# A change to a kernel

A Trainium2 kernel in Tile for eight cores. Each change is traced through the code before it is run; then its result is given, and at the end why.

## The inputs

From the reference program:

~~~python
kernel_name = 'mk_decoder_postln_d1_seqx_r8_f05ee3'
~~~

The reference program's inputs, by name, type and shape, before any split over the cores:

~~~text
x: bfloat16 [8, 128, 256]
ctx_2048: bfloat16 [8, 128, 256]
L0_attn_ln_g: bfloat16 [256]
L0_attn_ln_b: bfloat16 [256]
L0_attn_Wq: bfloat16 [256, 256]
L0_attn_bq: bfloat16 [256]
L0_attn_Wk: bfloat16 [256, 256]
L0_attn_bk: bfloat16 [256]
L0_attn_Wv: bfloat16 [256, 256]
L0_attn_bv: bfloat16 [256]
L0_attn_Wo: bfloat16 [256, 256]
L0_attn_bo: bfloat16 [256]
L0_xattn_ssm_kernel: bfloat16 [16, 256]
L0_xattn_D: bfloat16 [16]
L0_ffn_W_q: bfloat16 [256, 128]
L0_ffn_keys: bfloat16 [2, 64, 64]
L0_ffn_down_embed: bfloat16 [512, 256]
L0_ffn_up_embed: bfloat16 [512, 256]
L0_ffn_gate_w: bfloat16 [256, 1024]
L0_ffn_up_w: bfloat16 [256, 1024]
L0_ffn_down_w: bfloat16 [1024, 256]
~~~

## The kernel

This version passes the check below.

~~~python
import concourse.bass as bass
from concourse import mybir
from concourse.replica_groups import get_dma_mask_from_physical, logical_to_physical_core_id
BF = mybir.dt.bfloat16
F32 = mybir.dt.float32
ALU = mybir.AluOpType
ACT = mybir.ActivationFunctionType
AX = mybir.AxisListType
POOL = mybir.EngineType.Pool
SP = mybir.EngineType.SP
EPS = 1e-5
NEG = -1e30
BIG = 3e38
GROUP = [list(range(8))]
EIGHT = ('hbm', 'core_b', 'core_a')
BITS = tuple({"core_a": 2, "core_b": 1, "hbm": 0}[a] for a in EIGHT)
LN_EXP = "natural_log_exp_and_others"
SILU = "silu_and_others"
def input_shard_spec():
    return {
        "x": (EIGHT, None, None),
        "ctx_2048": (EIGHT, None, None),
        "L0_ffn_keys": (EIGHT[0], None, None),
    }
STORES = ((4,), (1, 3), (5, 6, 7), (2,))
def _bits(mask):
    return bin(mask).count("1")
def _batch(rank):
    return sum(((rank >> k) & 1) << (2 - j) for j, k in enumerate(BITS))
def _rank(batch):
    return sum(((batch >> (2 - j)) & 1) << k for j, k in enumerate(BITS))
def _phys(base, rank):
    return logical_to_physical_core_id(base + rank)
def kernel(tc, ins, outs):
    nc = tc.nc
    out = outs[0]
    ins = {k: v[:] for k, v in ins.items()}
    with (
        tc.sbuf_pool(name="sb", bufs=1) as sb,
        tc.tile_pool(name="dr", bufs=1, space=bass.MemoryType.DRAM) as dr,
        tc.psum_pool(name="ps", bufs=1) as ps,
    ):
        rcv = sb.tile([128, 2, 72], F32, name="rcv")
        gat = [sb.tile([128, len(g), 256], BF, name="gat%d" % k) for k, g in enumerate(STORES)]
        with tc.collective(replica_groups=GROUP, shared_outs=[rcv[:]] + [g[:] for g in gat], sems=1 + len(STORES)) as cc:
            with tc.manual_schedule():
                _body(tc, nc, ins, out, sb, dr, ps, rcv, gat, cc)
def _body(tc, nc, ins, out, sb, dr, ps, rcv, gat, cc):
    V, A, P, T, S = nc.vector, nc.scalar, nc.gpsimd, nc.tensor, nc.sync
    def bank(k, shape=(128, 512), dt=F32, name=None):
        return ps.tile(list(shape), dt, tag="b%d" % k, bufs=1, name=name)
    def mm(o, l, r, start, stop):
        T.matmul(o, lhsT=l, rhs=r, start=start, stop=stop, skip_group_check=True)
    def new(shape, dt, name):
        return sb.tile(list(shape), dt, name=name)
    def row(ap):
        return ap.rearrange("(o d) -> o d", o=1)
    A.preload_act_table_set(LN_EXP)
    x = new([128, 256], BF, "x")
    S.dma_start(out=x[:], in_=ins["x"][0])
    ctx = new([128, 256], BF, "ctx")
    S.dma_start(out=ctx[:], in_=ins["ctx_2048"][0])
    kpad = new([16, 384], BF, "kpad")
    V.memset(kpad[:], 0.0)
    S.dma_start(out=kpad[:, 128:384], in_=ins["L0_xattn_ssm_kernel"])
    brow = new([128, 2, 256], BF, "brow")
    V.memset(brow[:], 0.0)
    cols = new([128, 3, 2], BF, "cols")
    def column(eng, k, key):
        with nc.allow_non_contiguous_dma(reason="tiny vectors"):
            eng.dma_start(out=cols[:, k], in_=ins["L0_attn_" + key].rearrange("(c p) -> p c", p=128))
    def weight(name, n, key):
        t = new([128, 2, n], BF, name)
        S.dma_start(out=t[:], in_=ins[key].rearrange("(c p) n -> p c n", p=128))
        return t
    def rows(name, n, key):
        t = new([128, n, 256], BF, name)
        S.dma_start(out=t[:], in_=ins[key].rearrange("(c p) n -> p c n", p=128))
        return t
    column(S, 0, "ln_g")
    column(S, 1, "ln_b")
    wq = weight("wq", 256, "L0_attn_Wq")
    wk = weight("wk", 256, "L0_attn_Wk")
    S.dma_start(out=brow[0:1, 1], in_=row(ins["L0_attn_bk"]))
    wv = weight("wv", 256, "L0_attn_Wv")
    vec = new([1, 256], BF, "vec")
    S.dma_start(out=vec[:], in_=row(ins["L0_attn_bv"]))
    wo = new([128, 2, 256], BF, "wo")
    for c in range(2):
        S.dma_start(out=wo[:, c], in_=ins["L0_attn_Wo"].rearrange("(b i r) n -> i b r n", i=2, r=64)[c])
    column(S, 2, "bo")
    wr = weight("wr", 128, "L0_ffn_W_q")
    de = rows("de", 4, "L0_ffn_down_embed")
    kdram = dr.tile([16, 384], BF, name="kdram")
    toep = [new([128, 8, 256], BF, "toep%d" % g) for g in range(2)]
    kd = kdram[:]
    def toeplitz(g):
        S.dma_start(
            out=toep[g][:],
            in_=bass.AP(tensor=kd.tensor, offset=kd.offset + 1 + g * 8 * 384, ap=[[1, 128], [384, 8], [1, 256]]),
        )
    ident = new([128, 128], BF, "ident")
    V.memset(ident[:], 1.0)
    cmq = new([128, 128], BF, "cmq")
    V.memset(cmq[:], 0.0)
    warm = new([128, 512], BF, "warm")
    V.memset(warm[:], 0.0)
    cmk = new([128, 128], BF, "cmk")
    V.memset(cmk[:], BIG)
    ones = new([128, 128], BF, "ones")
    V.memset(ones[:], 1.0)
    eps_t = new([128, 1], F32, "eps_t")
    V.memset(eps_t[:], EPS)
    P.affine_select(out=ident[:], in_=ident[:], pattern=[[-1, 128]], compare_op=ALU.is_equal, fill=0.0, base=0, channel_multiplier=1)
    P.affine_select(out=cmq[:], in_=cmq[:], pattern=[[-1, 128]], compare_op=ALU.is_ge, fill=NEG, base=0, channel_multiplier=1)
    dvec = new([16, 1], BF, "dvec")
    P.dma_start(out=dvec[:], in_=ins["L0_xattn_D"].rearrange("(p o) -> p o", o=1))
    P.dma_start(out=brow[0:1, 0], in_=row(ins["L0_attn_bq"]))
    perm = new([128, 128], BF, "perm")
    P.tensor_copy(perm.rearrange("p (i h) -> p i h", h=16), ident.rearrange("p (h i) -> p i h", i=8))
    P.affine_select(out=cmk[:], in_=cmk[:], pattern=[[1, 128]], compare_op=ALU.is_ge, fill=0.0, base=0, channel_multiplier=-1)
    P.tensor_tensor(kpad[:, 128:129], kpad[:, 128:129], dvec[:], ALU.add)
    P.dma_start(out=kdram[:], in_=kpad[:])
    def ln_scale(st, n):
        mv = new([128, 2], F32, "mv" + n)
        V.bn_aggr(out=mv[:], in_=st)
        lg = new([128, 1], F32, "lg" + n)
        A.activation(out=lg[:], in_=mv[:, 1:2], func=ACT.Ln, bias=eps_t[:], scale=1.0)
        rs = new([128, 1], F32, "rs" + n)
        A.activation(out=rs[:], in_=lg[:], func=ACT.Exp, scale=-0.5)
        return mv, rs
    def sub_mean(dst, src, mv):
        V.tensor_scalar(out=dst, in0=src, scalar1=mv[:, 0:1], scalar2=None, op0=ALU.subtract)
    def times(eng, dst, src, s):
        eng.tensor_scalar(out=dst, in0=src, scalar1=s, scalar2=None, op0=ALU.mult)
    def causal_bias(t):
        mm(t[:], ident[:], cmq[:].rearrange("p (o k) -> p o k", o=1).broadcast_to([128, 4, 128]), True, False)
    def keep_warm(t, n):
        mm(t, warm[:, 0:128], warm[:, 0:n], False, False)
    warm_ps = bank(5, name="warm_ps")
    for k in range(2):
        mm(warm_ps[:], warm[:, 0:128], warm[:], True, True)
    st0 = new([128, 6], F32, "st0")
    V.bn_stats(out=st0[:], in_=x[:])
    mv0, rs0 = ln_scale(st0[:], "0")
    xc = new([128, 256], BF, "xc")
    sub_mean(xc[:], x[:], mv0)
    ctxr = new([128, 2, 128], BF, "ctxr")
    cx = ctx[:]
    V.tensor_copy(ctxr[:], bass.AP(tensor=cx.tensor, offset=cx.offset + 127, ap=[list(cx.ap[0]), [128, 2], [-1, 128]]))
    dg0 = new([128, 128], BF, "dg0")
    times(V, dg0[:], ident[:], rs0[:])
    s_t = [bank(i, name="s%d" % i) for i in range(4)]
    for i in range(4):
        causal_bias(s_t[i])
    xt_ps = [bank(k, (128, 128), name="xt_ps%d" % k) for k in (4, 6)]
    for c in range(2):
        mm(xt_ps[c][:], xc[:, c * 128:(c + 1) * 128], dg0[:], True, True)
    kc_ps = bank(7, (128, 2, 128), name="kc_ps")
    for m in range(2):
        mm(kc_ps[:, m], ctxr[:, m], perm[:], m == 0, m == 1)
    keep_warm(s_t[3][:, 0:256], 256)
    sel4 = new([128, 4], F32, "sel4")
    V.tensor_reduce(out=sel4[:], in_=ident.rearrange("p (i r) -> p r i", i=4)[:, 0:4, :], axis=AX.X, op=ALU.max)
    colf = new([128, 2, 2], F32, "colf")
    V.tensor_copy(colf[:], cols[:, 0:2])
    xt = new([128, 2, 128], BF, "xt")
    V.tensor_scalar(out=xt[:, 0], in0=xt_ps[0][:], scalar1=colf[:, 0, 0:1], scalar2=colf[:, 1, 0:1], op0=ALU.mult, op1=ALU.add)
    A.activation(out=xt[:, 1], in_=xt_ps[1][:], func=ACT.Identity, scale=colf[:, 0, 1:2], bias=colf[:, 1, 1:2])
    pm = new([128, 2], F32, "pm")
    V.tensor_reduce(out=pm[:], in_=ident.rearrange("p (i a d) -> p a i d", i=4, a=2), axis=AX.XY, op=ALU.max)
    vaug = new([128, 16, 17], BF, "vaug")
    V.memset(vaug[:], 1.0)
    nmx = new([128, 4, 32], BF, "nmx")
    V.memset(nmx[:], 0.0)
    kct = new([128, 2, 8, 16], BF, "kct")
    A.copy(kct[:], kc_ps.rearrange("p m (i h) -> p m i h", h=16))
    toeplitz(0)
    toeplitz(1)
    q_ps = [bank(k, (128, 128), name="q_ps%d" % k) for k in (5, 6)]
    k_ps = [bank(k, (128, 128), name="k_ps%d" % k) for k in (4, 7)]
    for j, (w, t) in enumerate(((wq, q_ps), (wk, k_ps))):
        for b in range(2):
            f = slice(b * 128, (b + 1) * 128)
            for c in range(2):
                mm(t[b][:], w[:, c, f], xt[:, c], c == 0, False)
            mm(t[b][:], brow[:, j, f], ones[:], False, True)
    qm = new([128, 2, 2, 128], BF, "qm")
    kt = new([128, 2, 128], BF, "kt")
    keep_warm(s_t[0][:], 512)
    for par in range(2):
        A.activation(out=qm[:, par, 0], in_=q_ps[0][:], func=ACT.Copy, scale=pm[:, par:par + 1])
        times(V, qm[:, par, 1], q_ps[1][:], pm[:, par:par + 1])
    A.copy(kt[:, 0], k_ps[0][:])
    V.tensor_copy(kt[:, 1], k_ps[1][:])
    rmat = new([128, 128], BF, "rmat")
    V.memset(rmat[:], 0.0)
    nj = new([128, 128], BF, "nj")
    V.memset(nj[:], -1.0 / 256)
    keyz = new([128, 2, 64], BF, "keyz")
    V.memset(keyz[:], 0.0)
    cen = new([128, 128], BF, "cen")
    V.tensor_scalar(out=cen[:], in0=ident[:], scalar1=-1.0 / 256, scalar2=None, op0=ALU.add)
    for hf in range(2):
        S.dma_start(out=keyz[hf * 64:(hf + 1) * 64, hf], in_=ins["L0_ffn_keys"][0])
    wu = weight("wu", 1024, "L0_ffn_up_w")
    wg = weight("wg", 1024, "L0_ffn_gate_w")
    wd = rows("wd", 8, "L0_ffn_down_w")
    ue = rows("ue", 4, "L0_ffn_up_embed")
    pick = new([128, 4, 128], BF, "pick")
    A.copy(pick[:], sel4[:].rearrange("p (j o) -> p j o", o=1).broadcast_to([128, 4, 128]))
    def rg(i):
        return slice(32 * i, 32 * i + 32)
    for b in range(2):
        for par in range(2):
            for i in range(4):
                j = 2 * b + par
                mm(s_t[i][:, j * 128:(j + 1) * 128], qm[rg(i), par, b], kt[rg(i), b], False, j == 3)
    v_ps = bank(5, (128, 256), name="v_ps")
    for c in range(2):
        mm(v_ps[:], xt[:, c], wv[:, c], c == 0, False)
    mm(v_ps[:], ones[0:1], vec[:], False, True)
    mean_wo = new([128, 2], F32, "mean_wo")
    scrap = new([128, 256], BF, "scrap")
    def row_mean(c):
        A.activation(out=scrap[:], in_=wo[:, c], func=ACT.Copy, scale=1.0 / 256, accum_out=mean_wo[:, c:c + 1])
    row_mean(0)
    A.copy(vaug[:, :, 0:16], v_ps.rearrange("p (h d) -> p h d", d=16))
    row_mean(1)
    st_t = {i: bank(4 + i, name="st%d" % i) for i in range(4)}
    def scores_t(order):
        for b in range(2):
            for i in order:
                mm(st_t[i][:, b * 256:(b + 1) * 256], kt[rg(i), b], qm[rg(i), :, b], b == 0, False)
    scores_t((0, 2, 3))
    scores_t((1,))
    pt = new([128, 4, 4, 128], BF, "pt")
    nmt = new([128, 128], BF, "nmt")
    def row_max(i):
        V.tensor_reduce(out=nmx[:, i, 0:4], in_=s_t[i].rearrange("p (j k) -> p j k", j=4), axis=AX.X, op=ALU.max, negate=True)
    nm_ps = {}
    def max_t(i):
        nm_ps[i] = bank(i, (128, 128), name="nm%d" % i)
        mm(nm_ps[i][rg(i)], nmx[:, i], ident[:], True, True)
    def max_evac(eng, i):
        eng(nmt[rg(i)], nm_ps[i][rg(i)])
    def sub_max(i):
        for j in range(4):
            mm(st_t[i][:, j * 128:(j + 1) * 128], pick[rg(i), j], nmt[rg(i)], False, j == 3)
    def expo(i):
        A.activation(out=pt[:, i].rearrange("p j q -> p (j q)"), in_=st_t[i][:], func=ACT.Exp, scale=0.25)
    def causal(i):
        V.tensor_tensor(pt[:, i], pt[:, i], cmk[:].rearrange("p (o q) -> p o q", o=1).broadcast_to([128, 4, 128]), ALU.min)
    av_ps, avn = {}, {}
    avt = new([128, 2, 128], BF, "avt")
    at_ps = {}
    def values(i):
        c = i // 2
        if i % 2 == 0:
            av_ps[c] = bank(1 + c, (128, 2, 2, 2, 17), name="av%d" % c)
        for j in range(4):
            mm(av_ps[c][:, j // 2, i % 2, j % 2], pt[:, i, j], vaug[:, 8 * (j // 2) + 2 * i + j % 2], True, True)
    rz = {}
    def inverse(c):
        rz[c] = new([128, 8], F32, "rz%d" % c)
        V.reciprocal(rz[c][:], av_ps[c].rearrange("p b i a e -> p (b i a) e")[:, :, 16])
    def average(c):
        avv = av_ps[c].rearrange("p b i a e -> p (b i a) e")
        avn[c] = new([128, 8, 16], BF, "avn%d" % c)
        V.tensor_tensor(avn[c][:], avv[:, :, 0:16], rz[c][:].rearrange("p (h o) -> p h o", o=1).broadcast_to([128, 8, 16]), ALU.mult)
    def turn(c):
        at_ps[c] = bank((3, 1)[c], (128, 128), BF, name="at%d" % c)
        T.transpose(at_ps[c][:], avn[c].rearrange("p h d -> p (h d)"), ident[:])
    kv = new([128, 2, 8, 8, 16], BF, "kv")
    cv = new([128, 2, 8, 2, 8, 8], BF, "cv")
    cv_ps = {}
    for m in range(2):
        P.tensor_tensor(
            kv[:, m],
            kct[:, m].rearrange("p i (o h) -> p i o h", o=1).broadcast_to([128, 8, 8, 16]),
            kct[:, m].rearrange("p (o j) h -> p o j h", o=1).broadcast_to([128, 8, 8, 16]),
            ALU.mult,
        )
    woc = new([128, 2, 256], BF, "woc")
    P.tensor_tensor(woc[:], wo[:], mean_wo[:].rearrange("p (c o) -> p c o", o=1).broadcast_to([128, 2, 256]), ALU.subtract)
    perm2 = new([128, 128], BF, "perm2")
    for d in range(2):
        P.tensor_copy(perm2.rearrange("p (d i h) -> p d h i", d=2, i=8)[:, d], ident.rearrange("p (d h i) -> p d h i", d=2, i=8)[:, d])
    permt = new([128, 128], BF, "permt")
    for d in range(2):
        P.tensor_copy(permt.rearrange("p (d h i) -> p d i h", d=2, i=8)[:, d], ident.rearrange("p (d i h) -> p d i h", d=2, i=8)[:, d])
    halves = new([128, 128], BF, "halves")
    for f in range(2):
        P.tensor_copy(halves.rearrange("p (h i f) -> p f i h", f=2, i=8)[:, f], ident.rearrange("p (f i h) -> p f i h", f=2, i=8)[:, f])
    def conv(hg, ks=range(4)):
        if 0 in ks:
            cv_ps[hg] = bank(4 + hg, (128, 4, 2, 64), name="cv%d" % hg)
        tp = toep[hg // 2]
        for k in ks:
            h = 4 * hg + k
            mm(cv_ps[hg][:, k], tp[:, h % 8, 0:128], kv[:, :, :, :, h].rearrange("p m i j -> p m (i j)"), k == 0, False)
            mm(cv_ps[hg][:, k, 1], tp[:, h % 8, 128:256], kv[:, 0, :, :, h].rearrange("p i j -> p (i j)"), False, k == 3)
    def conv_evac(eng, hg):
        eng(
            cv.rearrange("p m i d j h -> p (m i) d j h")[:, :, hg // 2, :, 4 * (hg % 2):4 * (hg % 2) + 4],
            cv_ps[hg].rearrange("p h m (i j) -> p (m i) j h", i=8),
        )
    for i in range(4):
        row_max(i)
    max_t(0)
    max_evac(A.copy, 0)
    keep_warm(st_t[3][:, 0:256], 256)
    max_t(1)
    max_evac(A.copy, 1)
    sub_max(0)
    expo(0)
    sub_max(1)
    max_t(2)
    max_evac(A.copy, 2)
    expo(1)
    max_t(3)
    max_evac(V.tensor_copy, 3)
    sub_max(2)
    expo(2)
    x1_ps = bank(0, (128, 256), name="x1_ps")
    def attended(part):
        if part == 0:
            mm(x1_ps[:], ident[:], xc[:], True, False)
        elif part == 1:
            for c in range(2):
                for m in range(2):
                    mm(x1_ps[:, m * 128:m * 128 + 128], cols[:, 2, c:c + 1].broadcast_to([128, 128]), cen[:] if c == m else nj[:], False, False)
        else:
            mm(x1_ps[:], avt[:, part - 2], woc[:, part - 2], False, part == 3)
    sub_max(3)
    expo(3)
    attended(0)
    causal(0)
    causal(1)
    conv(0)
    values(0)
    conv(1)
    values(1)
    causal(2)
    causal(3)
    inverse(0)
    conv_evac(A.copy, 0)
    values(2)
    average(0)
    attended(1)
    values(3)
    conv_evac(A.copy, 1)
    conv(2)
    inverse(1)
    turn(0)
    average(1)
    V.tensor_copy(avt[:, 0], at_ps[0][:])
    conv(3, (0, 1))
    conv_evac(A.copy, 2)
    turn(1)
    V.tensor_copy(avt[:, 1], at_ps[1][:])
    conv(3, (2, 3))
    conv_evac(V.tensor_copy, 3)
    attended(2)
    attended(3)
    junk = new([128, 256], BF, "junk")
    ss1 = new([128, 1], F32, "ss1")
    lg1 = new([128, 1], F32, "lg1")
    rs1 = new([128, 1], F32, "rs1")
    A.activation(out=junk[:], in_=x1_ps[:], func=ACT.Square, accum_out=ss1[:])
    A.activation(out=lg1[:], in_=ss1[:], func=ACT.Ln, scale=1.0 / 256, bias=eps_t[:])
    A.activation(out=rs1[:], in_=lg1[:], func=ACT.Exp, scale=-0.5)
    x1c = new([128, 256], BF, "x1c")
    V.tensor_copy(x1c[:], x1_ps[:])
    perms = new([128, 128], BF, "perms")
    times(V, perms[:], perm[:], rs1[:])
    perms2 = new([128, 128], BF, "perms2")
    A.activation(out=perms2[:], in_=perm2[:], func=ACT.Copy, scale=rs1[:])
    wrt_ps = bank(4, (128, 2, 128), name="wrt_ps")
    wrt = new([128, 2, 128], BF, "wrt")
    wqk = new([128, 2, 2, 64], BF, "wqk")
    for c in range(2):
        for k in range(2):
            mm(wrt_ps[:, c], wr[:, k], cen[:] if k == c else nj[:], c == 0 and k == 0, c == 1 and k == 1)
    det = new([128, 2, 4, 128], BF, "det")
    det_ps = {}
    def turn_down(c):
        det_ps[c] = bank(5 + c, (128, 4, 128), BF, name="det_ps%d" % c)
        for b in range(4):
            T.transpose(det_ps[c][:, b], de[:, b, c * 128:(c + 1) * 128], ident[:])
    qt_ps = [bank(k, (128, 128), name="qt_ps%d" % k) for k in (1, 2)]
    for m in range(2):
        mm(qt_ps[m][:], x1c[:, m * 128:(m + 1) * 128], perms[:], True, True)
    qx = new([128, 2, 8, 16], BF, "qx")
    V.tensor_copy(qx[:, 0].rearrange("p i h -> p (i h)"), qt_ps[0][:])
    A.copy(qx[:, 1].rearrange("p i h -> p (i h)"), qt_ps[1][:])
    turn_down(0)
    x2_ps = [bank(k, (128, 128), name="x2_ps%d" % k) for k in (0, 3)]
    for m in range(2):
        mm(x2_ps[m][:], perms2[:], x1c[:, m * 128:(m + 1) * 128], True, False)
    pr = new([128, 2, 8, 2, 8, 8], BF, "pr")
    def product(eng, m, i0, i1):
        eng.tensor_tensor(
            pr[:, m, i0:i1].rearrange("p i d j h -> p (i d) j h"),
            cv[:, m, i0:i1].rearrange("p i d j h -> p (i d) j h"),
            qx[:, m, i0:i1].rearrange("p i (d o h) -> p (i d) o h", d=2, o=1).broadcast_to([128, 2 * (i1 - i0), 8, 8]),
            ALU.mult,
        )
    def collect(m, i0, i1):
        last = (7, 4)[m]
        for i in range(i0, i1):
            mm(x2_ps[m][:], pr[:, m, i].rearrange("p d j h -> p (d j h)"), ident[:], False, i == last)
    A.copy(wrt[:], wrt_ps[:])
    A.copy(det[:, 0], det_ps[0][:])
    wqk_ps = bank(7, (128, 2, 128), name="wqk_ps")
    turn_down(1)
    product(P, 1, 5, 8)
    product(V, 0, 0, 4)
    collect(0, 0, 4)
    product(V, 0, 4, 8)
    for c in range(2):
        mm(wqk_ps[:, c], wrt[:, c], keyz.rearrange("p h k -> p (h k)"), c == 0, c == 1)
    A.copy(wqk.rearrange("p c h k -> p c (h k)"), wqk_ps[:])
    collect(0, 4, 8)
    product(V, 1, 0, 5)
    x2u = new([128, 256], BF, "x2u")
    A.copy(x2u[:, 0:128], x2_ps[0][:])
    collect(1, 5, 8)
    collect(1, 0, 5)
    A.copy(x2u[:, 128:256], x2_ps[1][:])
    A.copy(det[:, 1], det_ps[1][:])
    idle_ps = bank(5, name="idle_ps")
    def idle(n):
        for k in range(n):
            mm(idle_ps[:], warm[:, 0:128], warm[:], True, True)
    st2 = new([128, 2, 6], F32, "st2")
    for m in range(2):
        V.bn_stats(out=st2[:, m], in_=x2_ps[m][:])
    tu_ps = [bank(1 + c, (128, 128), BF, name="tu_ps%d" % c) for c in range(2)]
    for c in range(2):
        T.transpose(tu_ps[c][:], x2u[:, c * 128:(c + 1) * 128], ident[:])
    tu = new([128, 2, 128], BF, "tu")
    V.tensor_copy(tu[:, 0], tu_ps[0][:])
    A.copy(tu[:, 1], tu_ps[1][:])
    r_ps = bank(6, (128, 2, 64), name="r_ps")
    for c in range(2):
        mm(r_ps.rearrange("p f k -> p (f k)"), tu[:, c], wqk[:, c].rearrange("p f k -> p (f k)"), c == 0, c == 1)
    mv2, rs2 = ln_scale(st2[:], "2")
    permts = new([128, 128], BF, "permts")
    A.activation(out=permts[:], in_=permt[:], func=ACT.Copy, scale=rs2[:])
    top = new([128, 2, 8], F32, "top")
    x2c = new([128, 256], BF, "x2c")
    sub_mean(x2c[:], x2u[:], mv2)
    raw = new([128, 2, 72], F32, "raw")
    snd = new([128, 2, 72], F32, "snd")
    for d in range(2):
        V.max(out=top[:, d], in_=r_ps[:, d])
    for f in range(2):
        V.tensor_scalar(out=raw[:, f, 8:72], in0=r_ps[:, f], scalar1=top[:, f, 0:1], scalar2=None, op0=ALU.subtract)
    P.tensor_tensor(raw[:, :, 0:8], top[:], top[:, :, 0:1].broadcast_to([128, 2, 8]), ALU.subtract)
    A.activation(out=snd[:], in_=raw[:], func=ACT.Exp, scale=rs2[:])
    A.preload_act_table_set(SILU)
    t2_ps = [bank(k, (128, 128), name="t2_ps%d" % k) for k in (0, 3)]
    for c in range(2):
        mm(t2_ps[c][:], x2c[:, c * 128:(c + 1) * 128], permts[:], True, True)
    o_ps = bank(2, (128, 256), name="o_ps")
    mm(o_ps[:], permts[:], x2c[:], True, False)
    t2 = new([128, 2, 128], BF, "t2")
    for c in range(2):
        V.tensor_copy(t2[:, c], t2_ps[c][:])
    for arm in tc.SwitchCoreId([POOL], n=128):
        c = arm.logical % 8
        base = arm.logical - c
        b = _batch(c)
        n = 16 if b < 4 else 72
        for d in sorted(range(2), key=lambda d: (_rank(2 * (b % 4) + d) ^ c) & 4, reverse=True):
            ph = _phys(base, _rank(2 * (b % 4) + d))
            for hf in range(2):
                cc.remote_dma(
                    rcv[64 * hf:64 * hf + 64, b // 4, 0:n], snd[64 * d:64 * d + 64, hf, 0:n], remote_sem=cc.sems[0], pid=ph % 8,
                    routing_id=arm.pa.rid, dma_engine_mask=get_dma_mask_from_physical(int(arm), ph),
                )
        tot = 2 * sum(_bits(get_dma_mask_from_physical(_phys(base, s), int(arm))) for s in (_rank(b // 2), _rank(4 + b // 2)))
        cc.wait_inc(cc.sems[0], tot, acquire=[rcv[:]])
    def blocks(t, w, b2, halves_first=False):
        order = [(b, c) for b in range(4) for c in range(2)]
        if halves_first:
            order.sort(key=lambda bc: bc[1])
        for k, (b, c) in enumerate(order):
            blk = 4 * b2 + b
            mm(t[:, b * 128:(b + 1) * 128], w[:, c, blk * 128:(blk + 1) * 128], t2[:, c], k == 0, k == 7)
    sg = new([128, 2, 512], BF, "sg")
    hh = new([128, 8, 128], BF, "hh")
    sz = new([128, 4, 128], BF, "sz")
    g_ps = [bank(k, name="g_ps%d" % k) for k in (6, 7)]
    u_ps = [bank(4 + b2, name="u_ps%d" % b2) for b2 in range(2)]
    for b2 in range(2):
        blocks(g_ps[b2], wg, b2, b2 == 0)
        A.activation(out=sg[:, b2], in_=g_ps[b2][:], func=ACT.Silu)
    for b2 in range(2):
        blocks(u_ps[b2], wu, b2)
    z_ps = bank(3, name="z_ps")
    for b in range(4):
        for c in range(2):
            mm(z_ps[:, b * 128:(b + 1) * 128], det[:, c, b], t2[:, c], b == 0 and c == 0, b == 3 and c == 1)
    ex, ext, ey, eyt = rcv[:, 0, 8:16], rcv[:, 0, 0:8], rcv[:, 1, 8:72], rcv[:, 1, 0:8]
    def outer(eng, dst, a, b, na, nb):
        eng.tensor_tensor(
            dst,
            a.rearrange("p (a o) -> p a o", o=1).broadcast_to([128, na, nb]),
            b.rearrange("p (o b) -> p o b", o=1).broadcast_to([128, na, nb]),
            ALU.mult,
        )
    p64 = new([128, 8, 8], F32, "p64")
    p512 = [new([128, 4, 64], F32, "p512%d" % k) for k in range(2)]
    t8 = new([128, 8], F32, "t8")
    gw = new([128, 2, 256], BF, "gw")
    acc = new([128, 2], F32, "acc")
    zs = new([128, 1], F32, "zs")
    rzs = new([128, 1], F32, "rzs")
    dz = new([128, 128], BF, "dz")
    gt_ps = [bank(k, (128, 2, 128), name="gt_ps%d" % k) for k in range(2)]
    we = new([128, 4, 128], BF, "we")
    def hidden(b0, b1):
        k, f = b0 // 4, slice(b0 % 4 * 128, (b1 - 1) % 4 * 128 + 128)
        V.tensor_tensor(hh[:, b0:b1].rearrange("p b t -> p (b t)"), u_ps[k][:, f], sg[:, k, f], ALU.mult)
    def gate(k):
        pf = p512[k].rearrange("p a b -> p (a b)")
        V.scalar_tensor_tensor(out=gw[:, k], in0=pf, scalar=t8[:, 7:8], in1=pf, op0=ALU.is_ge, op1=ALU.mult, accum_out=acc[:, k:k + 1])
    def turn_gate(k):
        for b in range(2):
            mm(gt_ps[k][:, b], gw[:, k, b * 128:b * 128 + 128], dz[:], b == 0, (k, b) == (0, 1))
    def dense(bs):
        for b in bs:
            mm(o_ps[:], hh[:, b], wd[:, b], False, False)
    def weigh(k):
        V.tensor_tensor(we[:, 2 * k:2 * k + 2], gt_ps[k][:], sz[:, 2 * k:2 * k + 2], ALU.mult)
    def sparse(k):
        for b in range(2 * k, 2 * k + 2):
            mm(o_ps[:], we[:, b], ue[:, b], False, b == 3)
    outer(V, p64[:], ext, eyt, 8, 8)
    for k in range(2):
        outer(P, p512[k][:], ex[:, 4 * k:4 * k + 4], ey, 4, 64)
    V.max(out=t8[:], in_=p64.rearrange("p a b -> p (a b)"))
    V.tensor_reduce(out=zs[:], in_=t8[:], axis=AX.X, op=ALU.add)
    gate(0)
    V.reciprocal(rzs[:], zs[:])
    A.activation(out=dz[:], in_=halves[:], func=ACT.Copy, scale=rzs[:])
    ub = new([128, 256], BF, "ub")
    A.copy(ub[:], u_ps[1][:, 256:512])
    P.tensor_tensor(hh[:, 6:8].rearrange("p b t -> p (b t)"), ub[:], sg[:, 1, 256:512], ALU.mult)
    A.activation(out=sz.rearrange("p b t -> p (b t)"), in_=z_ps[:], func=ACT.Silu)
    A.preload_act_table_set(LN_EXP)
    hidden(0, 4)
    gate(1)
    hidden(4, 6)
    V.scalar_tensor_tensor(out=rmat[:, 127:128], in0=zs[:], scalar=acc[:, 0:1], in1=acc[:, 1:2], op0=ALU.subtract, op1=ALU.subtract)
    turn_gate(0)
    dense(range(4))
    turn_gate(1)
    mm(gt_ps[1][:, 1], rmat[:], dz[:], False, True)
    dense(range(4, 8))
    weigh(0)
    sparse(0)
    weigh(1)
    sparse(1)
    st3 = new([128, 6], F32, "st3")
    V.bn_stats(out=st3[:], in_=o_ps[:])
    mv3, rs3 = ln_scale(st3[:], "3")
    oc = new([128, 256], F32, "oc")
    sub_mean(oc[:], o_ps[:], mv3)
    o = new([128, 256], BF, "o")
    times(V, o[:], oc[:], rs3[:])
    for arm in tc.SwitchCoreId([POOL, SP], n=128):
        c = arm.logical % 8
        base = arm.logical - c
        b = _batch(c)
        if c != 0:
            ph = _phys(base, 0)
            k = [b in g for g in STORES].index(True)
            cc.remote_dma(
                gat[k][:, STORES[k].index(b)], o[:], remote_sem=cc.sems[1 + k], pid=ph % 8,
                routing_id=arm.pa.rid, dma_engine_mask=get_dma_mask_from_physical(int(arm), ph),
            )
        else:
            nc.sync.dma_start(out=out[0], in_=o[:])
            for k, g in enumerate(STORES):
                tot = sum(_bits(get_dma_mask_from_physical(_phys(base, _rank(s)), int(arm))) for s in g)
                cc.wait_inc(cc.sems[1 + k], tot, acquire=[gat[k][:]])
                step = g[1] - g[0] if len(g) > 1 else 1
                dst = out[g[0]:g[0] + step * len(g)].rearrange("(b k) p d -> k p b d", k=step)[0]
                nc.sync.dma_start(out=dst, in_=gat[k][:])
~~~

## The check

Each version is built for the chip and then run in the instruction-level simulator with its race detector on. The run must end, and the outputs must be finite and agree with the reference within bounds. A version can fail by a data race, a semaphore race, a deadlock, NaN or inf, wrong values, a read of memory that it has not written, or a refusal by the build. The simulator fills memory that was never written with NaN and refuses most reads of bytes that still belong to an earlier tile. Tile gives a tile its slot at its first write; tiles of one tag take their slots in the order in which the code first writes them, while other ready work may be reordered; a deadlock over slots is found when the kernel is built.

## Change 1, to the kernel above

~~~diff
--- before.py
+++ after.py
@@ -61,6 +61,10 @@
     ctx = new([128, 256], BF, "ctx")
     S.dma_start(out=ctx[:], in_=ins["ctx_2048"][0])
     kpad = new([16, 384], BF, "kpad")
+    warm = new([128, 512], BF, "warm")
+    ident = new([128, 128], BF, "ident")
+    V.memset(ident[:], 1.0)
+    V.memset(warm[:], 0.0)
     V.memset(kpad[:], 0.0)
     S.dma_start(out=kpad[:, 128:384], in_=ins["L0_xattn_ssm_kernel"])
     brow = new([128, 2, 256], BF, "brow")
@@ -82,9 +86,9 @@
     wq = weight("wq", 256, "L0_attn_Wq")
     wk = weight("wk", 256, "L0_attn_Wk")
     S.dma_start(out=brow[0:1, 1], in_=row(ins["L0_attn_bk"]))
-    wv = weight("wv", 256, "L0_attn_Wv")
     vec = new([1, 256], BF, "vec")
     S.dma_start(out=vec[:], in_=row(ins["L0_attn_bv"]))
+    wv = weight("wv", 256, "L0_attn_Wv")
     wo = new([128, 2, 256], BF, "wo")
     for c in range(2):
         S.dma_start(out=wo[:, c], in_=ins["L0_attn_Wo"].rearrange("(b i r) n -> i b r n", i=2, r=64)[c])
@@ -99,12 +103,8 @@
             out=toep[g][:],
             in_=bass.AP(tensor=kd.tensor, offset=kd.offset + 1 + g * 8 * 384, ap=[[1, 128], [384, 8], [1, 256]]),
         )
-    ident = new([128, 128], BF, "ident")
-    V.memset(ident[:], 1.0)
     cmq = new([128, 128], BF, "cmq")
     V.memset(cmq[:], 0.0)
-    warm = new([128, 512], BF, "warm")
-    V.memset(warm[:], 0.0)
     cmk = new([128, 128], BF, "cmk")
     V.memset(cmk[:], BIG)
     ones = new([128, 128], BF, "ones")
@@ -224,16 +224,14 @@
     scrap = new([128, 256], BF, "scrap")
     def row_mean(c):
         A.activation(out=scrap[:], in_=wo[:, c], func=ACT.Copy, scale=1.0 / 256, accum_out=mean_wo[:, c:c + 1])
+    A.copy(vaug[:, :, 0:16], v_ps.rearrange("p (h d) -> p h d", d=16))
     row_mean(0)
-    A.copy(vaug[:, :, 0:16], v_ps.rearrange("p (h d) -> p h d", d=16))
-    row_mean(1)
     st_t = {i: bank(4 + i, name="st%d" % i) for i in range(4)}
     def scores_t(order):
         for b in range(2):
             for i in order:
                 mm(st_t[i][:, b * 256:(b + 1) * 256], kt[rg(i), b], qm[rg(i), :, b], b == 0, False)
     scores_t((0, 2, 3))
-    scores_t((1,))
     pt = new([128, 4, 4, 128], BF, "pt")
     nmt = new([128, 128], BF, "nmt")
     def row_max(i):
@@ -282,16 +280,15 @@
             ALU.mult,
         )
     woc = new([128, 2, 256], BF, "woc")
-    P.tensor_tensor(woc[:], wo[:], mean_wo[:].rearrange("p (c o) -> p c o", o=1).broadcast_to([128, 2, 256]), ALU.subtract)
+    def center_wo(c):
+        P.tensor_tensor(woc[:, c], wo[:, c], mean_wo[:, c:c + 1].broadcast_to([128, 256]), ALU.subtract)
+    center_wo(0)
     perm2 = new([128, 128], BF, "perm2")
     for d in range(2):
         P.tensor_copy(perm2.rearrange("p (d i h) -> p d h i", d=2, i=8)[:, d], ident.rearrange("p (d h i) -> p d h i", d=2, i=8)[:, d])
     permt = new([128, 128], BF, "permt")
     for d in range(2):
         P.tensor_copy(permt.rearrange("p (d h i) -> p d i h", d=2, i=8)[:, d], ident.rearrange("p (d i h) -> p d i h", d=2, i=8)[:, d])
-    halves = new([128, 128], BF, "halves")
-    for f in range(2):
-        P.tensor_copy(halves.rearrange("p (h i f) -> p f i h", f=2, i=8)[:, f], ident.rearrange("p (f i h) -> p f i h", f=2, i=8)[:, f])
     def conv(hg, ks=range(4)):
         if 0 in ks:
             cv_ps[hg] = bank(4 + hg, (128, 4, 2, 64), name="cv%d" % hg)
@@ -307,9 +304,10 @@
         )
     for i in range(4):
         row_max(i)
+    keep_warm(st_t[3][:, 0:256], 256)
     max_t(0)
     max_evac(A.copy, 0)
-    keep_warm(st_t[3][:, 0:256], 256)
+    scores_t((1,))
     max_t(1)
     max_evac(A.copy, 1)
     sub_max(0)
@@ -321,6 +319,7 @@
     max_t(3)
     max_evac(V.tensor_copy, 3)
     sub_max(2)
+    keep_warm(st_t[3][:, 0:256], 256)
     expo(2)
     x1_ps = bank(0, (128, 256), name="x1_ps")
     def attended(part):
@@ -334,6 +333,11 @@
             mm(x1_ps[:], avt[:, part - 2], woc[:, part - 2], False, part == 3)
     sub_max(3)
     expo(3)
+    row_mean(1)
+    center_wo(1)
+    halves = new([128, 128], BF, "halves")
+    for f in range(2):
+        P.tensor_copy(halves.rearrange("p (h i f) -> p f i h", f=2, i=8)[:, f], ident.rearrange("p (f i h) -> p f i h", f=2, i=8)[:, f])
     attended(0)
     causal(0)
     causal(1)
~~~

### Trace

1. Hunks in order.
 - `ident` and `warm` are allocated, with their memsets, before the `kpad` memset.
 - The `wv` load goes after the `vec` load on the S queue.
 - The old `ident`/`warm` lines go.
 - The `vaug` copy precedes `row_mean(0)`; `row_mean(1)` and `scores_t((1,))` leave this place (bank 5, `mean_wo`, `scrap`).
 - `woc` is split by `center_wo(c)`; `center_wo(0)` stays and `halves` leaves.
 - `keep_warm(st_t[3])` goes before `max_t(0)`; `scores_t((1,))` goes after `max_evac(A.copy, 0)`.
 - A second `keep_warm` on bank 7 follows `sub_max(2)`.
 - `row_mean(1)`, `center_wo(1)` and `halves` follow `expo(3)`.

2. Names and first writes. `new` is defined before the moved `ident` and `warm`. Each is still created once, with the same shape and dtype, so the space total does not grow. `V.memset(ident[:], 1.0)` precedes `P.affine_select(out=ident[:]...`, its first other access. `warm` is zeroed before `warm_ps`. `kpad` keeps its order: memset, load over columns 128:384, add, store to `kdram`.

3. `vec` and `wv` are separate tiles, each read only by the `v_ps` matmuls: `wv[:, c]` for c = 0, 1, then `vec[:]`. Tracked dependencies on those reads cover either load order.

4. Does bank 5 change hands correctly? Tag b5 order of first writes is `warm_ps`, `q_ps[0]`, `v_ps`, `st1`, `cv1`. Moving `scores_t((1,))` later places no other b5 tile between `v_ps` and `st1`; the lines passed over write banks 4, 6, 7 and 0. `st1` needs the `vaug` copy to have read `v_ps`, and that copy now comes earlier on the Scalar queue. `cv1` comes only at `conv(1)`, after `expo(1)` in the text.

5. Is `st1` complete before its readers? The PE order is now: scores 0, 2, 3; keep_warm; `max_t(0)`; scores 1; `max_t(1)`; `sub_max(0)`; `sub_max(1)`. For i = 1, b = 0 writes columns 0:256 with start, and b = 1 writes 256:512 without it, onto cleared bits, thus overwriting. `sub_max(1)` adds at j = 0..3 with start False, and then `expo(1)` reads. The first start still precedes every accumulation. `kt` and `qm` are not rewritten in between.

6. Could the new order form a cycle? `max_t(0)` waits for `row_max(0)` on Vector, which reads `s_t[0]`, finished earlier on PE. Scores 1 waits for the `vaug` copy, which Scalar issues before `max_evac(A.copy, 0)`; that copy waits for `v_ps`, earlier on PE. Every edge points back in the text, so PE and Scalar do not wait on each other in a ring.

7. Keep_warm on bank 7. `mm(t, warm[:, 0:128], warm[:, 0:n], False, False)` adds zeros. For the first, `st_t[3]` columns 0:256 were written by score i = 3, so the bits are set and zero is added to finite data. The second comes after `sub_max(2)` and before `sub_max(3)`; the only reader, `expo(3)`, follows both.

8. Does a full-array write adjacent to a row-tile write in bank 7 collide? The warning in the Trainium skill's PSUM page concerns different row tiles of one tiling mode running together in one bank. `keep_warm` contracts over all 128 rows and so uses row group 3 itself, while score 3 and `sub_max(3)` use rows 96:128. They share array rows rather than sitting in disjoint row tiles, and the TensorE page has matmuls start and complete in program order. No Scalar or Vector access to bank 7 lies in that window: `expo(2)` reads bank 6.

9. The split mean. `row_mean(0)` writes `mean_wo[:, 0:1]`; `center_wo(0)` reads only that column and `wo[:, 0]`. `row_mean(1)` writes column 1 before `center_wo(1)` reads it. Shapes are [128, 256], [128, 256] and [128, 1] broadcast to [128, 256], all in SBUF, so legal for GpSimd. `scrap` is rewritten on the same queue and never read. `woc[:, 1]` is first read by `attended(3)`, much later.

10. Does Pool stall something needed by Scalar? `center_wo(1)` waits on `row_mean(1)`, behind `expo(3)`. The chain to `expo(3)` needs nothing that Pool issues after `kv`, and `conv` uses only `kv` and `toep`, both issued earlier. The moved `halves` copies read `ident` and are first read by the `dz` activation. No cycle appears.

11. Weighing. No fault was found. The riskiest new access is `scores_t((1,))` in bank 5, closed by `A.copy(vaug[:, :, 0:16], ...)` before it and `sub_max(1)` after it. Next is the row-tile neighbour in bank 7, closed by the shared rows and PE order. The forecast is a pass with unchanged values.

Verdict before the run: it passes the check (chance of passing: 94 in 100).

### Result

The version passed the check.

## Why change 1 passed

A near version read memory that it had not written, or went out of bounds:

~~~text
concourse.bass_interp.WorkerFailure: Worker process crashed during simulation: 1 (exit code 1), 2 (exit code 1), 3 (exit code 1), 4 (exit code 1), 5 (exit code 1), 6 (exit code 1), 7 (exit code 1), 8 (exit code 1)
Worker 1 raised RuntimeError: Attempt to read data for sbuf tensor mean_wo_284 (id: 58) accessed memory that's uninitialized
(The other workers' errors are in this exception's `raised`, and on stderr.)
~~~

From that version to this one:

~~~diff
--- before.py
+++ after.py
@@ -290,8 +290,4 @@
     for d in range(2):
         P.tensor_copy(permt.rearrange("p (d h i) -> p d i h", d=2, i=8)[:, d], ident.rearrange("p (d i h) -> p d i h", d=2, i=8)[:, d])
-    center_wo(1)
-    halves = new([128, 128], BF, "halves")
-    for f in range(2):
-        P.tensor_copy(halves.rearrange("p (h i f) -> p f i h", f=2, i=8)[:, f], ident.rearrange("p (f i h) -> p f i h", f=2, i=8)[:, f])
     def conv(hg, ks=range(4)):
         if 0 in ks:
@@ -339,4 +335,8 @@
     expo(3)
     row_mean(1)
+    center_wo(1)
+    halves = new([128, 128], BF, "halves")
+    for f in range(2):
+        P.tensor_copy(halves.rearrange("p (h i f) -> p f i h", f=2, i=8)[:, f], ident.rearrange("p (f i h) -> p f i h", f=2, i=8)[:, f])
     attended(0)
     causal(0)
~~~

The version passes because each moved reader still follows its writer in the text. The easiest place to break was the split of `woc`. `row_mean(1)` moved down to just after `expo(3)`, and it alone writes `mean_wo[:, 1:2]`; `center_wo(1)` reads that column. The line that keeps it right is `center_wo(1)` placed directly after `row_mean(1)`. Dependencies are recorded as instructions are traced, so the Pool subtraction waits for the Scalar accumulator.

The near version left `center_wo(1)` and `halves` after the `permt` copies, ahead of `row_mean(1)`. At that point nothing had written column 1, so there was no earlier write to wait for. Its message names `mean_wo_284` as read while uninitialized, which is that subtraction's third operand.

The moved `scores_t((1,))` also holds. The `vaug` copy reads `v_ps` before bank 5 passes to `st1`, and both halves of `st1` are written before `sub_max(1)` adds to them and `expo(1)` reads.

The deciding rule, that memory must be written before it is read, comes from the stated check and the message.

The trace in hindsight. The forecast was right. Step 9 decided it: column 0 is written before `center_wo(0)` and column 1 before `center_wo(1)`, the very order the near version broke. Step 8 is incomplete, not refuted: "They share array rows rather than sitting in disjoint row tiles" argues from shared rows of `keep_warm` and score 3, and the skill's PSUM page does not spell out a full-array matmul beside a row tile. The result settles this for the simulator only; on a chip, not run. Step 10's Pool order and step 6's absence of a cycle are settled for this build. Step 4's bank order, `warm_ps`, `q_ps[0]`, `v_ps`, `st1`, `cv1`, recounts correctly as far as it goes; `det_ps[0]` and `u_ps[1]` follow in that bank, unchanged. One clause of step 4 is false, without effect on the verdict: "the lines passed over write banks 4, 6, 7 and 0". `scores_t((0, 2, 3))` precedes the moved call in both versions, so the lines it passes write only banks 7 (`keep_warm`) and 0 (`max_t(0)`) of PSUM.

To carry over. When one operation is split by column and its producer is moved later, check that each column's writer still precedes that column's reader in the program text, since a reader placed first has no write to wait for.
